# A change to a kernel

A Trainium2 kernel in raw Bass. Each change is traced through the code before it is run; then its result is given, and at the end why.

## The inputs

The reference program's inputs, by name, type and shape:

~~~text
r_dense_proj: float32 [2048, 128]
ids: int32 [2048, 26]
tbl_0: float32 [125000, 128]
tbl_1: float32 [1250, 128]
tbl_2: float32 [12500, 128]
tbl_3: float32 [1000, 128]
tbl_4: float32 [1250, 128]
tbl_5: float32 [12500, 128]
tbl_6: float32 [12500, 128]
tbl_7: float32 [12500, 128]
tbl_8: float32 [1000, 128]
tbl_9: float32 [1250, 128]
tbl_10: float32 [1000, 128]
tbl_11: float32 [12500, 128]
tbl_12: float32 [1000, 128]
tbl_13: float32 [1250, 128]
tbl_14: float32 [1000, 128]
tbl_15: float32 [1000, 128]
tbl_16: float32 [1250, 128]
tbl_17: float32 [12500, 128]
tbl_18: float32 [1250, 128]
tbl_19: float32 [12500, 128]
tbl_20: float32 [1250, 128]
tbl_21: float32 [1000, 128]
tbl_22: float32 [12500, 128]
tbl_23: float32 [1250, 128]
tbl_24: float32 [1250, 128]
tbl_25: float32 [1250, 128]
W_top1: float32 [607, 512]
b_top1: float32 [512]
W_top2: float32 [512, 256]
b_top2: float32 [256]
W_top3: float32 [256, 1]
~~~

## The kernel

This version passes the check below. Lines that stand in the diff are not repeated here, as marked.

~~~python
from contextlib import ExitStack
import concourse.bass as bass
from concourse import mybir
F32 = mybir.dt.float32
F32R = mybir.dt.float32r
I32 = mybir.dt.int32
ACT = mybir.ActivationFunctionType
ALU = mybir.AluOpType
P = 128
# ... lines 10 to 16 stand in the diff
KP = ROWS_HOT // KT
NH, NC = len(HOT), len(COLD)
# ... lines 19 to 25 stand in the diff
GG = 4
STEPS = GT // GG
NPAIR = NV * (NV - 1) // 2
ZK = 3
ZP = NPAIR // ZK
H1, H2 = 512, 256
# ... lines 32 to 37 stand in the diff
SLOTS = (0,) + tuple(1 + t for t in HOT) + tuple(1 + t for t in COLD)
def pair_rows():
    rows = []
    for m in range(1, NV):
        for n in range(m):
            a, b = sorted((SLOTS[n], SLOTS[m]))
# ... lines 44 to 53 stand in the diff
        def sb(name, shape, dt=F32):
            return ctx.enter_context(nc.sbuf_tensor(name, shape, dt))
        def sem(name):
            return ctx.enter_context(nc.semaphore(name))
        ident = sb("ident", [P, P])
# ... lines 59 to 65 stand in the diff
        rows = sb("rows", [P, 2, NC, D])
        X = sb("X", [P, TILES, P * NS])
        G = sb("G", [P, NV, GROUPS])
        Zt = sb("Zt", [P, J, NPAIR])
        dense_x = sb("dense_x", [P, CHUNK])
        dense_m = sb("dense_m", [P, CHUNK])
        z_hi = sb("z_hi", [P, ZK + 1, PAIR], F32R)
        z_lo = sb("z_lo", [P, ZK + 1, PAIR], F32R)
        w1_hi = sb("w1_hi", [P, ZK + 1, H1], F32R)
        w1_lo = sb("w1_lo", [P, ZK + 1, H1], F32R)
        w2_sb = sb("w2_sb", [P, M1, H2])
        w3_sb = sb("w3_sb", [P, M2])
        b1_sb = sb("b1_sb", [P, M1])
# ... lines 79 to 87 stand in the diff
        ps_hot = ctx.enter_context(nc.psum_tensor("ps_hot", [P, 512], F32))
# ... lines 89 to 94 stand in the diff
        ids_used = sem("ids_used")
        hot_loaded = [sem(f"hot_loaded_{q}") for q in range(NH)]
        slots_free = sem("slots_free")
        w1_loaded = sem("w1_loaded")
        small_loaded = sem("small_loaded")
        dense_x_loaded = sem("dense_x_loaded")
        dense_m_loaded = sem("dense_m_loaded")
        ident_zero = sem("ident_zero")
        ident_ready = sem("ident_ready")
        pad_ready = sem("pad_ready")
        iota_ready = sem("iota_ready")
        row_no_ready = sem("row_no_ready")
        hot_hi_ready = sem("hot_hi_ready")
        hot_ready = sem("hot_ready")
        wd_ready = sem("wd_ready")
        w_hi_ready = sem("w_hi_ready")
        w_ready = sem("w_ready")
        onehot_ready = sem("onehot_ready")
        onehot_used = sem("onehot_used")
        hot_in_x = sem("hot_in_x")
        dense_in_x = sem("dense_in_x")
        xt_done = sem("xt_done")
        xt_in_x = sem("xt_in_x")
# ... lines 118 to 124 stand in the diff
        zd_ready = sem("zd_ready")
        h1_done = sem("h1_done")
        h1_ready = sem("h1_ready")
        h2_done = sem("h2_done")
# ... lines 129 to 148 stand in the diff
                sp.dma_start(hot_raw(q)[0:KP, :], hot_tables[q].rearrange("(p k) d -> p (k d)", k=KT)
# ... lines 150 to 201 stand in the diff
            def gather_tile(c, t, first):
                k = TILES * c + t
                r = t % 2
                for q in range(NC):
                    if q % GB == 0 and not (first and t < 2):
                        pool.wait_ge(xt_done, TB * (k - 2) + q // GB + 1)
                    if q == 0:
                        pool.wait_ge(idx_loaded[t], 16 * (c + 1))
                    if q % GB == 0 and not first:
                        pool.sem_inc(slots_free, 1)
                    pool.indirect_dma_start(rows[:, r, q, :], None, cold_tables[q],
                                            bass.IndirectOffsetOnAxis(ap=idx_sb[:, t, q:q + 1], axis=0)
                                            ).then_inc(gathered[r][q // GB], 16)
            def chunk(c, first, last):
                for t in range(TILES):
                    if first and t == 0:
                        gather_tile(c, t, first)
                        pool.memset(ident[:, :], 0.0).then_inc(ident_zero, 1)
                        pool.wait_ge(ident_zero, 1)
                        pool.affine_select(out=ident[:, :], in_=ident[:, :], compare_op=ALU.not_equal, fill=1.0,
                                           base=0, pattern=[[-1, P]], channel_multiplier=1).then_inc(ident_ready, 1)
                    else:
                        gather_tile(c, t, first)
            chunk(0, True, False)
            with pool.Fori(1, CHUNKS - 1) as c:
                chunk(c, False, False)
            chunk(CHUNKS - 1, False, True)
        @block.tensor
        def _(pe):
            def hot_step(pair, half):
                q, part = half // 2, half % 2
                n = NH * pair + q
                pe.wait_ge(onehot_ready, HALVES * pair + half + 1)
                if part == 0:
                    pe.wait_ge(hot_in_x, n)
                for k in range(HALF):
                    for w in (tab_hi, tab_lo):
                        last = nc.tensor.matmul(ps_hot[:, 0:PAIR], w[0:KP, q, part * HALF + k, :],
                                                onehot[0:KP, part, k, :],
                                                start=(part == 0 and k == 0 and w is tab_hi),
                                                stop=(part == 1 and k == HALF - 1 and w is tab_lo))
                last.then_inc(onehot_used, 1)
# ... lines 244 to 255 stand in the diff
                bank = b % 2
                if b == 0:
                    pe.wait_ge(hot_in_x, NH * (2 * c + t // 2 + 1))
                    pe.wait_ge(dense_in_x, 2 * (2 * c + t // 2 + 1))
                    pe.wait_ge(xt_in_x, TB * (k + 1))
                if not first_use:
                    pe.wait_ge(gram_in_g, STEPS * k + b - 1)
                for i in range(GG):
                    at = (GG * b + i) * J * NS
                    four = X[:, t, at:at + J * NS]
# ... lines 266 to 303 stand in the diff
                    pe.wait_ge(zd_ready, U + 1)
                    if i >= 2:
                        pe.wait_ge(h1_ready, M1 * U + i - 1)
                    cols = slice(i * P, (i + 1) * P)
                    for k in (ZK, 0, 1, 2):
                        kp = P if k == ZK else ZP
                        last = three_passes(ps_m[:, bank, 0:PAIR],
                                            lambda r: w1_hi[0:r, k, cols], lambda r: w1_lo[0:r, k, cols],
                                            lambda r: z_hi[0:r, k, :], lambda r: z_lo[0:r, k, :],
                                            kp, k == ZK, k == ZK - 1)
                    last.then_inc(h1_done, 1)
                elif what == "h2":
                    pe.wait_ge(h1_ready, M1 * U + M1)
                    cols = slice(i * P, (i + 1) * P)
                    for k in range(M1):
                        last = nc.tensor.matmul(ps_m[:, bank, 0:PAIR], w2_sb[:, k, cols], h1[:, k, :],
                                                start=(k == 0), stop=(k == M1 - 1))
                    last.then_inc(h2_done, 1)
                else:
                    pe.wait_ge(h2_ready, M2 * U + M2)
                    for k in range(M2):
                        last = nc.tensor.matmul(ps_m[0:1, bank, 0:PAIR], w3_sb[:, k:k + 1], h2[:, k, :],
# ... lines 326 to 331 stand in the diff
                        gram_step(c, t, b, first and t == 0 and b < 2)
                        turn = b - (STEPS - TB)
                        if turn >= 0 and not (last and t == TILES - 1):
                            if t == TILES - 1:
                                turn_step(c + 1, 0, turn, False)
                            else:
# ... lines 338 to 346 stand in the diff
                hot_step(0, half)
            pe.wait_ge(ident_ready, 1)
            for b in range(TB):
                turn_step(0, 0, b, b < 2)
            pe.wait_ge(pad_ready, 1)
            chunk(0, True, False)
            pe.wait_ge(w_ready, 1)
            pe.wait_ge(small_loaded, 64)
# ... lines 355 to 363 stand in the diff
                return X[:, 2 * h:2 * h + 2, :].rearrange("p t (s n) -> p t s n", n=NS)
            def hot_evac(c, h, pair, q):
                act.wait_ge(onehot_used, HALVES * pair + 2 * q + 2)
                if q == 0:
                    act.wait_ge(dense_x_loaded, 16 * (c + 1))
                    for t in range(2):
                        nc.scalar.copy(
                            pair_in_x(c, h)[:, t, :, 0].rearrange("p (g j) -> p g j", j=J),
                            dense_x[:, :].rearrange("p (j g) -> p g j", j=J)[:, GT * (2 * h + t):GT * (2 * h + t + 1), :])\
                          .then_inc(dense_in_x, 1)
                nc.scalar.copy(pair_in_x(c, h)[:, :, :, 1 + q],
# ... lines 375 to 383 stand in the diff
                g0 = GT * t + GG * b
                for j in range(J):
                    q = slice(32 * j, 32 * j + 32)
                    last = nc.scalar.copy(
# ... lines 388 to 401 stand in the diff
                    nc.scalar.activation(h1[:, i, :], ps_m[:, bank, 0:PAIR], ACT.Relu, bias=b1_sb[:, i:i + 1]
                                         ).then_inc(h1_ready, 1)
                elif what == "h2":
                    act.wait_ge(h2_done, M2 * U + i + 1)
# ... lines 406 to 411 stand in the diff
                    for b in range(STEPS):
                        s = STEPS * (t % 2) + b
                        gram_evac(c, t, b)
                        turn = b - (STEPS - TB)
                        if turn >= 0 and not (last and t == TILES - 1):
                            if t == TILES - 1:
                                turn_evac(c + 1, 0, turn)
                            else:
                                turn_evac(c, t + 1, turn)
                        half = hot_half(s)
                        if half is not None and half % 2 == 1 and not (last and t >= 2):
                            if t >= 2:
# ... lines 424 to 431 stand in the diff
                               ).then_inc(hot_hi_ready, 1)
            for q in range(NH):
                hot_evac(0, 0, 0, q)
            act.wait_ge(w1_loaded, 32)
            nc.scalar.copy(w1_hi[0:ZP, 0:ZK, :], w1_raw[0:ZP, 0:ZK, :]).then_inc(w_hi_ready, 1)
            act.wait_ge(wd_ready, 1)
            nc.scalar.copy(w1_hi[:, ZK, :], w1_raw[:, ZK, :]).then_inc(w_hi_ready, 1)
            act.wait_ge(small_loaded, 64)
            for b in range(TB):
                turn_evac(0, 0, b)
            act.wait_ge(w_ready, 1)
            chunk(0, True, False)
# ... lines 444 to 520 stand in the diff
            nc.vector.tensor_tensor(w1_raw[:, ZK, :], w1_raw[:, ZK, :], w1_raw[:, ZK + 1, :], ALU.add).then_inc(wd_ready, 1)
            dve.wait_ge(w_hi_ready, 1)
            nc.vector.tensor_tensor(w1_lo[0:ZP, 0:ZK, :], w1_raw[0:ZP, 0:ZK, :], w1_hi[0:ZP, 0:ZK, :], ALU.subtract)
# ... lines 524 to 537 stand in the diff
    from concourse.bass_utils import run_bass_kernel_spmd
    a = {n: np.asarray(v) for n, v in inputs.items()}
    ids = a["ids"].reshape(CHUNKS, J, TILES, GT, NT)
    idx = np.ascontiguousarray(ids[..., list(COLD)].transpose(3, 1, 0, 2, 4)).reshape(P, CHUNKS * TILES, NC)
    ids_rows = np.ascontiguousarray(ids[..., list(HOT)].transpose(0, 4, 2, 3, 1)).reshape(CHUNKS, NH, 2, PAIR)
    ids_rows = np.ascontiguousarray(ids_rows.transpose(0, 2, 1, 3)).reshape(2 * CHUNKS, NH, PAIR)
    w1 = a["W_top1"]
    arrays = {
        "idx": idx,
        "ids_rows": ids_rows,
        "dense_t": np.ascontiguousarray(a["r_dense_proj"].T),
        "w1_pairs": np.ascontiguousarray(w1[np.array(pair_rows())]),
        "w1_dense": np.ascontiguousarray(np.concatenate([w1[0:D], w1[D + NPAIR:]])),
        "b1": a["b_top1"], "w2": a["W_top2"], "b2": a["b_top2"], "w3": a["W_top3"],
    }
    for t in HOT + COLD:
        arrays[f"tbl_{t}"] = a[f"tbl_{t}"]
    nc = bacc.Bacc("TRN2", target_bir_lowering=False, num_devices=1)
    ap = {n: nc.dram_tensor(n, v.shape, mybir.dt.from_np(v.dtype), kind="ExternalInput").ap()
          for n, v in arrays.items()}
    out = nc.dram_tensor("out", (BATCH, 1), F32, kind="ExternalOutput").ap()
    dlrm_kernel(nc, ap["idx"], ap["ids_rows"], ap["dense_t"], [ap[f"tbl_{t}"] for t in HOT],
                [ap[f"tbl_{t}"] for t in COLD], ap["w1_pairs"], ap["w1_dense"], ap["b1"], ap["w2"], ap["b2"],
                ap["w3"], out)
    r = run_bass_kernel_spmd(nc, [arrays], core_ids=[0])
    return r.results[0]["out"]
~~~

## The check

Each version is built for the chip and then run in the instruction-level simulator with its race detector on. The run must end, and the outputs must be finite and agree with the reference within bounds. A version can fail by a data race, a semaphore race, a deadlock, NaN or inf, wrong values, a read of memory that it has not written, or a refusal by the build. The simulator fills memory that was never written with NaN and refuses most reads of bytes that still belong to an earlier tile. The race detector takes semaphore waits and drains, with what follows from them, as order. Queue order serves between TensorE's matmuls and transposes, except in the row-tile case below; on another engine it does not order a compute instruction's write after an earlier compute instruction's read, whatever the distance. It also counts as data races, when nothing orders them, two engines on one PSUM bank and 32-partition quadrant, reads included; two matmuls from different row tiles of one tiling mode into one bank and quadrant; and two Pool instructions in which different Q7 cores both read or both write the same 16 partitions, the cores being counted from each operand's start partition. A wait on an engine's compute instruction covers its earlier compute instructions. Most reads of SBUF or PSUM bytes last written under another tensor's name are refused, padding included.

## Change 1, to the kernel above

~~~diff
--- before.py
+++ after.py
@@ -10,7 +10,7 @@
 BATCH, D = 2048, 128
 NT = 26
 NV = NT + 1
-HOT = (3, 8, 10, 12, 14, 15)
+HOT = (3, 8, 10, 12, 14, 15, 21)
 COLD = tuple(t for t in range(NT) if t not in HOT)
 ROWS_HOT = 1000
 KT = 8
@@ -19,7 +19,8 @@
 CHUNK, TILES, PAIR = 512, 4, 256
 CHUNKS = BATCH // CHUNK
 GB = 4
-TB = NC // GB
+STEP_TABLES = [range(q, min(q + GB, NC)) for q in range(0, NC, GB)]
+TB = len(STEP_TABLES)
 J = 4
 GROUPS = CHUNK // J
 GT = GROUPS // TILES
@@ -32,6 +33,7 @@
 M1, M2 = H1 // P, H2 // P
 TRI = [range(m, min(m + 4, NV)) for m in range(1, NV, 4)]
 NTRI = len(TRI)
+TRI_EVEN, TRI_ODD = (NTRI + 1) // 2, NTRI // 2
 NS = 32
 HALF = KT // 2
 HALVES = 2 * NH
@@ -44,10 +46,30 @@
             rows.append(D + a * NV - a * (a + 1) // 2 + b - a - 1)
     return rows
 def hot_half(s):
-    return 3 * (s // 4) + s % 4 if s % 4 < 3 else None
-MLP_AT = {1: ("z", 0), 2: ("z", 1), 3: ("z", 2), 5: ("h1", 0), 7: ("h1", 1), 9: ("h1", 2),
-          11: ("h1", 3), 13: ("h2", 0), 14: ("h2", 1), 15: ("y", 0)}
-MLP_ITEMS = list(MLP_AT.values())
+    return 7 * (s // 8) + s % 8 if s % 8 < 7 else None
+MLP_ITEMS = [("z", 0), ("z", 1), ("z", 2), ("h1", 0), ("h1", 1), ("h1", 2), ("h1", 3),
+             ("h2", 0), ("h2", 1), ("y", 0)]
+SPREAD = (1, 2, 3, 5, 7, 9, 11, 13, 14, 15)
+def mlp_plan(last):
+    plan = {s: [] for s in range(TILES * STEPS)}
+    if not last:
+        for u in range(2):
+            for s, item in zip(SPREAD, MLP_ITEMS):
+                plan[2 * STEPS * u + s].append((u, *item))
+    else:
+        for u in range(2):
+            for s, item in zip((0, 1, 1, 2, 3, 4, 5, 6, 7, 8), MLP_ITEMS):
+                plan[STEPS * u + s].append((u, *item))
+        plan[2 * STEPS].append(("triangle", None, None))
+        for s, item in zip((2, 3, 4, 5, 7, 9, 11, 13, 14, 15), MLP_ITEMS):
+            plan[2 * STEPS + s].append(("half 0", *item))
+    return plan
+NOTHING = {s: [] for s in range(TILES * STEPS)}
+def unit_of(c, unit):
+    if unit in (0, 1):
+        return 2 * (c - 1) + unit, slice(2 * unit, 2 * unit + 2), slice(0, GROUPS), c
+    h = int(unit[-1])
+    return 2 * (CHUNKS - 1) + h, slice(0, J), slice(h * GROUPS // 2, (h + 1) * GROUPS // 2), CHUNKS + h
 def dlrm_kernel(nc, idx, ids_rows, dense_t, hot_tables, cold_tables, w1_pairs, w1_dense, b1, w2, b2, w3, out):
     ctx = ExitStack()
     with ctx:
@@ -59,7 +81,7 @@
         row_no_i = sb("row_no_i", [P, KT], I32)
         row_no = sb("row_no", [P, KT])
         idx_sb = sb("idx_sb", [P, TILES, NC], I32)
-        ids_b = sb("ids_b", [P, NH, PAIR], I32)
+        ids_b = sb("ids_b", [P, 2, PAIR], I32)
         tab_hi = sb("tab_hi", [P, NH, KT, D], F32R)
         tab_lo = sb("tab_lo", [P, NH, KT, D], F32R)
         onehot = sb("onehot", [P, 2, HALF, PAIR], F32R)
@@ -79,9 +101,9 @@
         b2_sb = sb("b2_sb", [P, M2])
         h1 = sb("h1", [P, M1, PAIR])
         h2 = sb("h2", [P, M2, PAIR])
-        y_sb = sb("y_sb", [1, CHUNK])
+        y_sb = sb("y_sb", [1, PAIR])
         def hot_raw(q):
-            return X[:, 2 + q // 3, (q % 3) * KT * D:(q % 3 + 1) * KT * D]
+            return X[:, 2 + q // 4, (q % 4) * KT * D:(q % 4 + 1) * KT * D]
         g_flat = G[:, :, :].rearrange("p m g -> p (m g)")
         w1_raw = g_flat[:, 0:(ZK + 2) * H1].rearrange("p (k n) -> p k n", k=ZK + 2)
         ps_ids = ctx.enter_context(nc.psum_tensor("ps_ids", [P, 2, PAIR], F32))
@@ -89,6 +111,17 @@
         ps_xt = ctx.enter_context(nc.psum_tensor("ps_xt", [P, 2, GB * P], F32))
         ps_g = ctx.enter_context(nc.psum_tensor("ps_g", [P, 2, 512], F32))
         ps_m = ctx.enter_context(nc.psum_tensor("ps_m", [P, 2, 512], F32))
+        def dense_of(unit, js, gs):
+            src = dense_m if unit in (0, 1) else dense_x
+            return src[:, :].rearrange("p (j g) -> p j g", j=J)[:, js, gs]
+        def by_member(z, js):
+            return z[:, ZK, :].rearrange("p (j g) -> p j g", j=js.stop - js.start)
+        def pack_triangle(copy, i, gn):
+            for o, m in enumerate(TRI[i]):
+                off = m * (m - 1) // 2
+                last = copy(Zt[0:gn, :, off:off + m],
+                            ps_m[0:gn, i % 2, o * P:(o + 1) * P].rearrange("p (j n) -> p j n", j=J)[:, :, 0:m])
+            return last
         idx_loaded = [sem(f"idx_loaded_{t}") for t in range(TILES)]
         gathered = [[sem(f"gathered_{r}_{b}") for b in range(TB)] for r in range(2)]
         ids_loaded = [sem(f"ids_loaded_{h}") for h in range(2)]
@@ -118,7 +151,8 @@
         gram_done = sem("gram_done")
         gram_in_g = sem("gram_in_g")
         tri_done = sem("tri_done")
-        zt_ready = sem("zt_ready")
+        zt_even = sem("zt_even")
+        zt_odd = sem("zt_odd")
         z_done = sem("z_done")
         z_hi_ready = sem("z_hi_ready")
         z_ready = sem("z_ready")
@@ -129,20 +163,34 @@
         h2_ready = sem("h2_ready")
         y_done = sem("y_done")
         y_ready = sem("y_ready")
-        stored = [sem(f"stored_{u}") for u in range(2)]
+        y_free = sem("y_free")
+        stored = sem("stored")
         block = ctx.enter_context(nc.Block())
         @block.sync
         def _(sp):
-            def load_ids(pair, h):
-                sp.dma_start(ids_b[0:KP, 3 * h:3 * h + 3, :],
-                             ids_rows[bass.ds(pair, 1), 3 * h:3 * h + 3, :].broadcast_to([KP, 3, PAIR])
-                             ).then_inc(ids_loaded[h], 16)
-            def store(chunk, u):
-                sp.dma_start(out[bass.ds(chunk * CHUNK + u * PAIR, PAIR), :].rearrange("s o -> o s"),
-                             y_sb[0:1, u * PAIR:(u + 1) * PAIR]).then_inc(stored[u], 16)
+            def load_ids(c, m):
+                pair, q = 2 * c + m // NH, m % NH
+                if isinstance(c, int) and 2 * NH * c + m < 2:
+                    pass
+                else:
+                    sp.wait_ge(ids_used, 2 * NH * c + m - 1)
+                sp.dma_start(ids_b[0:KP, m % 2:m % 2 + 1, :],
+                             ids_rows[bass.ds(pair, 1), q:q + 1, :].broadcast_to([KP, 1, PAIR])
+                             ).then_inc(ids_loaded[m % 2], 16)
+            def store(c, unit):
+                U, js, gs, _ = unit_of(c, unit)
+                sp.wait_ge(y_ready, U + 1)
+                chunk_no = c - 1 if unit in (0, 1) else CHUNKS - 1
+                rows_out = out[bass.ds(chunk_no * CHUNK, CHUNK), :].rearrange("(j g) o -> o j g", j=J)
+                sp.dma_start(rows_out[:, js, gs],
+                             y_sb[0:1, :].rearrange("o (j g) -> o j g", j=js.stop - js.start)).then_inc(stored, 16)
+                sp.wait_ge(stored, 16 * (U + 1))
+                sp.sem_inc(y_free, 1)
             def load_idx(k, t):
                 sp.dma_start(idx_sb[:, t, :], idx[:, bass.ds(k, 1), :].rearrange("p o q -> p (o q)")
                              ).then_inc(idx_loaded[t], 16)
+            def load_dense_x(c):
+                sp.dma_start(dense_x[:, :], dense_t[:, bass.ds(c * CHUNK, CHUNK)]).then_inc(dense_x_loaded, 16)
             for t in range(TILES):
                 load_idx(t, t)
             for q in range(NH):
@@ -150,52 +198,54 @@
                              ).then_inc(hot_loaded[q], 16)
                 if q < 2:
                     load_ids(0, q)
-            sp.dma_start(dense_x[:, :], dense_t[:, 0:CHUNK]).then_inc(dense_x_loaded, 16)
+            load_dense_x(0)
+            sp.sem_inc(y_free, 1)
+            for m in range(2, 5):
+                load_ids(0, m)
             sp.dma_start(w1_raw[0:ZP, 0:ZK, :], w1_pairs.rearrange("(k p) n -> p k n", p=ZP)).then_inc(w1_loaded, 16)
             sp.dma_start(w1_raw[:, ZK:ZK + 2, :], w1_dense.rearrange("(k p) n -> p k n", p=P)).then_inc(w1_loaded, 16)
+            load_ids(0, 5)
             sp.dma_start(w2_sb[:, :, :], w2.rearrange("(k p) n -> p k n", p=P)).then_inc(small_loaded, 16)
+            load_ids(0, 6)
             sp.dma_start(w3_sb[:, :], w3.rearrange("(k p) o -> p (k o)", p=P), allow_slow_non_contiguous=True).then_inc(small_loaded, 16)
             sp.dma_start(b1_sb[:, :], b1.rearrange("(k p) -> p k", p=P), allow_slow_non_contiguous=True).then_inc(small_loaded, 16)
             sp.dma_start(b2_sb[:, :], b2.rearrange("(k p) -> p k", p=P), allow_slow_non_contiguous=True).then_inc(small_loaded, 16)
-            for h in range(2):
-                sp.wait_ge(ids_used, 3 * h + 3)
-                load_ids(1, h)
+            for m in range(NH, NH + 2):
+                load_ids(0, m)
             def next_idx(c, t):
                 sp.wait_ge(xt_done, TB * (TILES * c + t + 1))
                 load_idx(TILES * (c + 1) + t, t)
             def chunk(c, first, last):
-                if not last:
-                    next_idx(c, 0)
-                    sp.wait_ge(dense_in_x, 4 * c + 4)
-                    sp.dma_start(dense_x[:, :], dense_t[:, bass.ds((c + 1) * CHUNK, CHUNK)]).then_inc(dense_x_loaded, 16)
-                    for h in range(2):
-                        sp.wait_ge(ids_used, NH * (2 * c + 1) + 3 * h + 3)
-                        load_ids(2 * c + 2, h)
-                    next_idx(c, 1)
+                for i in range(2 * NH if not last else NH - 2):
+                    load_ids(c, NH + 2 + i)
+                    if not last:
+                        if i == 1:
+                            next_idx(c, 0)
+                        if i == 3:
+                            sp.wait_ge(dense_in_x, 4 * c + 4)
+                            load_dense_x(c + 1)
+                        if i == 5:
+                            next_idx(c, 1)
+                        if i == 8 and not first:
+                            store(c, 0)
+                        if i == 9:
+                            next_idx(c, 2)
+                        if i == 10:
+                            if not first:
+                                sp.wait_ge(zd_ready, 2 * c)
+                            sp.dma_start(dense_m[:, :], dense_t[:, bass.ds(c * CHUNK, CHUNK)]).then_inc(dense_m_loaded, 16)
+                        if i == 12:
+                            next_idx(c, 3)
                 if not first:
-                    sp.wait_ge(y_ready, 2 * c - 1)
-                    store(c - 1, 0)
-                if not last:
-                    next_idx(c, 2)
-                    for h in range(2):
-                        sp.wait_ge(ids_used, NH * (2 * c + 2) + 3 * h + 3)
-                        load_ids(2 * c + 3, h)
-                    next_idx(c, 3)
-                if not first:
-                    sp.wait_ge(zd_ready, 2 * c)
-                sp.dma_start(dense_m[:, :], dense_t[:, bass.ds(c * CHUNK, CHUNK)]).then_inc(dense_m_loaded, 16)
-                if not first:
-                    sp.wait_ge(y_ready, 2 * c)
-                    store(c - 1, 1)
+                    if last:
+                        store(c, 0)
+                    store(c, 1)
             chunk(0, True, False)
             with sp.Fori(1, CHUNKS - 1) as c:
                 chunk(c, False, False)
             chunk(CHUNKS - 1, False, True)
-            for u in range(2):
-                sp.wait_ge(y_ready, 2 * CHUNKS - 1 + u)
-                store(CHUNKS - 1, u)
-            for u in range(2):
-                sp.wait_ge(stored[u], 16 * CHUNKS)
+            store(CHUNKS, "half 0")
+            store(CHUNKS, "half 1")
         @block.gpsimd
         def _(pool):
             pool.iota(row_no_i[:, :], pattern=[[1, KT]], base=0, channel_multiplier=KT).then_inc(iota_ready, 1)
@@ -244,12 +294,11 @@
             def turn_step(c, t, b, first_use):
                 bank = (TB * t + b) % 2
                 done = TB * (TILES * c + t) + b
-                pe.wait_ge(gathered[t % 2][b], 16 * GB * (2 * c + t // 2 + 1))
+                pe.wait_ge(gathered[t % 2][b], 16 * len(STEP_TABLES[b]) * (2 * c + t // 2 + 1))
                 if not first_use:
                     pe.wait_ge(xt_in_x, done - 1)
-                for i in range(GB):
-                    last = nc.tensor.transpose(ps_xt[:, bank, i * P:(i + 1) * P], rows[:, t % 2, GB * b + i, :],
-                                               ident[:, :])
+                for i, q in enumerate(STEP_TABLES[b]):
+                    last = nc.tensor.transpose(ps_xt[:, bank, i * P:(i + 1) * P], rows[:, t % 2, q, :], ident[:, :])
                 last.then_inc(xt_done, 1)
             def gram_step(c, t, b, first_use):
                 k = TILES * c + t
@@ -266,38 +315,37 @@
                     last = nc.tensor.matmul(ps_g[:, bank, i * J * NV:(i + 1) * J * NV], four,
                                             four.rearrange("p (j n) -> p j n", n=NS)[:, :, 0:NV], start=True, stop=True)
                 last.then_inc(gram_done, 1)
-            def triangle(c, first):
-                pe.wait_ge(gram_in_g, STEPS * TILES * (c + 1))
+            def triangle(units, runs, gs, grams):
+                pe.wait_ge(gram_in_g, grams)
                 for i, ms in enumerate(TRI):
                     if i >= 2:
-                        pe.wait_ge(zt_ready, NTRI * c + i - 1)
-                    elif not first:
-                        if i == 0:
-                            pe.wait_ge(h2_ready, M2 * 2 * c)
-                        else:
-                            pe.wait_ge(y_ready, 2 * c)
+                        pe.wait_ge((zt_even, zt_odd)[i % 2], (TRI_EVEN, TRI_ODD)[i % 2] * runs + i // 2)
+                    elif units is not None:
+                        pe.wait_ge((h2_ready, y_ready)[i], (M2, 1)[i] * units)
                     for o, m in enumerate(ms):
-                        last = nc.tensor.transpose(ps_m[:, i % 2, o * P:(o + 1) * P], G[:, m, :], ident[:, :])
+                        last = nc.tensor.transpose(ps_m[0:gs.stop - gs.start, i % 2, o * P:(o + 1) * P], G[:, m, gs],
+                                                   ident[:, :])
                     last.then_inc(tri_done, 1)
             def three_passes(acc, w_hi, w_lo, x_hi, x_lo, rows_k, start, stop):
                 nc.tensor.matmul(acc, w_hi(rows_k), x_hi(rows_k), start=start, stop=False)
                 nc.tensor.matmul(acc, w_hi(rows_k), x_lo(rows_k), start=False, stop=False)
                 return nc.tensor.matmul(acc, w_lo(rows_k), x_hi(rows_k), start=False, stop=stop)
-            def mlp_item(c, u, what, i):
-                U = 2 * (c - 1) + u
-                n = MLP_ITEMS.index((what, i))
-                bank = n % 2
+            def mlp_item(c, unit, what, i):
+                U, js, gs, runs = unit_of(c, unit)
+                bank = MLP_ITEMS.index((what, i)) % 2
+                gn = gs.stop - gs.start
                 if what == "z":
-                    pe.wait_ge(zt_ready, NTRI * c)
-                    if i == 0 and u == 1:
+                    pe.wait_ge(zt_even, TRI_EVEN * runs)
+                    pe.wait_ge(zt_odd, TRI_ODD * runs)
+                    if i == 0 and unit == 1:
                         pe.wait_ge(h2_ready, M2 * U)
-                    elif i == 1 and u == 1:
+                    elif i == 1 and unit == 1:
                         pe.wait_ge(y_ready, U)
                     elif i == 2:
                         pe.wait_ge(z_ready, ZK * U + 1)
-                    for jj in range(2):
-                        last = nc.tensor.transpose(ps_m[0:ZP, bank, jj * P:(jj + 1) * P],
-                                                   Zt[:, 2 * u + jj, i * ZP:(i + 1) * ZP], ident[:, :])
+                    for jj, j in enumerate(range(js.start, js.stop)):
+                        last = nc.tensor.transpose(ps_m[0:ZP, bank, jj * gn:(jj + 1) * gn],
+                                                   Zt[0:gn, j, i * ZP:(i + 1) * ZP], ident[0:gn, 0:gn])
                     last.then_inc(z_done, 1)
                 elif what == "h1":
                     pe.wait_ge(z_ready, ZK * U + ZK)
@@ -326,6 +374,7 @@
                                                 start=(k == 0), stop=(k == M2 - 1))
                     last.then_inc(y_done, 1)
             def chunk(c, first, last):
+                plan = mlp_plan(last) if not first else NOTHING
                 for t in range(TILES):
                     for b in range(STEPS):
                         s = STEPS * (t % 2) + b
@@ -338,9 +387,15 @@
                                 turn_step(c, t + 1, turn, False)
                         if hot_half(s) is not None and not (last and t >= 2):
                             hot_step(2 * c + 1 + t // 2, hot_half(s))
-                        if not first and s in MLP_AT:
-                            mlp_item(c, t // 2, *MLP_AT[s])
-                triangle(c, first)
+                        for unit, what, i in plan[STEPS * t + b]:
+                            if unit == "triangle":
+                                triangle(2 * c, c, slice(0, GROUPS // 2), STEPS * TILES * c + STEPS * TILES // 2)
+                            else:
+                                mlp_item(c, unit, what, i)
+                if last:
+                    triangle(2 * c + 1, c + 1, slice(GROUPS // 2, GROUPS), STEPS * TILES * (c + 1))
+                else:
+                    triangle(None if first else 2 * c, c, slice(0, GROUPS), STEPS * TILES * (c + 1))
             for half in range(HALVES):
                 if half % 2 == 0:
                     pe.wait_ge(hot_ready, half // 2 + 1)
@@ -355,9 +410,8 @@
             with pe.Fori(1, CHUNKS - 1) as c:
                 chunk(c, False, False)
             chunk(CHUNKS - 1, False, True)
-            for u in range(2):
-                for what, i in MLP_ITEMS:
-                    mlp_item(CHUNKS, u, what, i)
+            for what, i in MLP_ITEMS:
+                mlp_item(CHUNKS, "half 1", what, i)
         @block.scalar
         def _(act):
             def pair_in_x(c, h):
@@ -375,9 +429,10 @@
                                ps_hot[:, 0:PAIR].rearrange("p (t s) -> p t s", t=2)).then_inc(hot_in_x, 1)
             def turn_evac(c, t, b):
                 act.wait_ge(xt_done, TB * (TILES * c + t) + b + 1)
-                n0 = 1 + NH + GB * b
-                nc.scalar.copy(X[:, t, :].rearrange("p (s n) -> p s n", n=NS)[:, :, n0:n0 + GB],
-                               ps_xt[:, (TB * t + b) % 2, :].rearrange("p (n s) -> p s n", n=GB)).then_inc(xt_in_x, 1)
+                n0, nq = 1 + NH + GB * b, len(STEP_TABLES[b])
+                nc.scalar.copy(X[:, t, :].rearrange("p (s n) -> p s n", n=NS)[:, :, n0:n0 + nq],
+                               ps_xt[:, (TB * t + b) % 2, 0:nq * P].rearrange("p (n s) -> p s n", n=nq)
+                               ).then_inc(xt_in_x, 1)
             def gram_evac(c, t, b):
                 k = TILES * c + t
                 act.wait_ge(gram_done, STEPS * k + b + 1)
@@ -388,14 +443,19 @@
                         G[q, :, g0:g0 + GG],
                         ps_g[q, b % 2, 0:GG * J * NV].rearrange("p (i m) -> p m i", i=GG)[:, NV * j:NV * (j + 1), :])
                 last.then_inc(gram_in_g, 1)
-            def mlp_item(c, u, what, i):
-                U = 2 * (c - 1) + u
+            def triangle(runs, gn):
+                for i in range(1, NTRI, 2):
+                    act.wait_ge(tri_done, NTRI * runs + i + 1)
+                    pack_triangle(nc.scalar.copy, i, gn).then_inc(zt_odd, 1)
+            def mlp_item(c, unit, what, i):
+                U, js, gs, _ = unit_of(c, unit)
                 bank = MLP_ITEMS.index((what, i)) % 2
                 if what == "z":
                     act.wait_ge(z_done, ZK * U + i + 1)
                     if i == 0:
-                        act.wait_ge(dense_m_loaded, 16 * c)
-                        nc.scalar.copy(z_hi[:, ZK, :], dense_m[:, u * PAIR:(u + 1) * PAIR]).then_inc(z_hi_ready, 1)
+                        if unit in (0, 1):
+                            act.wait_ge(dense_m_loaded, 16 * c)
+                        nc.scalar.copy(by_member(z_hi, js), dense_of(unit, js, gs)).then_inc(z_hi_ready, 1)
                     nc.scalar.copy(z_hi[0:ZP, i, :], ps_m[0:ZP, bank, 0:PAIR]).then_inc(z_hi_ready, 1)
                 elif what == "h1":
                     act.wait_ge(h1_done, M1 * U + i + 1)
@@ -406,6 +466,7 @@
                     nc.scalar.activation(h2[:, i, :], ps_m[:, bank, 0:PAIR], ACT.Relu, bias=b2_sb[:, i:i + 1]
                                          ).then_inc(h2_ready, 1)
             def chunk(c, first, last):
+                plan = mlp_plan(last) if not first else NOTHING
                 if not first:
                     act.wait_ge(tri_done, NTRI * c)
                 for t in range(TILES):
@@ -424,8 +485,12 @@
                                 hot_evac(c + 1, 0, 2 * c + 2, half // 2)
                             else:
                                 hot_evac(c, 1, 2 * c + 1, half // 2)
-                        if not first and s in MLP_AT:
-                            mlp_item(c, t // 2, *MLP_AT[s])
+                        for unit, what, i in plan[STEPS * t + b]:
+                            if unit == "triangle":
+                                triangle(c, GROUPS // 2)
+                            else:
+                                mlp_item(c, unit, what, i)
+                triangle(c + 1 if last else c, GROUPS // 2 if last else GROUPS)
             for q in range(NH):
                 act.wait_ge(hot_loaded[q], 16)
                 nc.scalar.copy(tab_hi[0:KP, q, :, :].rearrange("p k d -> p (k d)"), hot_raw(q)[0:KP, :]
@@ -444,77 +509,76 @@
             with act.Fori(1, CHUNKS - 1) as c:
                 chunk(c, False, False)
             chunk(CHUNKS - 1, False, True)
-            for u in range(2):
-                for what, i in MLP_ITEMS:
-                    mlp_item(CHUNKS, u, what, i)
+            for what, i in MLP_ITEMS:
+                mlp_item(CHUNKS, "half 1", what, i)
         @block.vector
         def _(dve):
-            def make_onehot(pair, half):
+            def make_onehot(c, odd, half):
+                pair = 2 * c + odd
                 q, part = half // 2, half % 2
                 done = HALVES * pair + half
+                slot = (NH * odd + q) % 2
                 if part == 0:
-                    h = q // 3
-                    dve.wait_ge(ids_loaded[h], 16 * (pair + 1))
-                    nc.vector.tensor_copy(ps_ids[0:KP, q % 2, :], ids_b[0:KP, q, :]).then_inc(ids_used, 1)
+                    dve.wait_ge(ids_loaded[slot], 16 * (NH * c + (NH * odd + q) // 2 + 1))
+                    nc.vector.tensor_copy(ps_ids[0:KP, slot, :], ids_b[0:KP, slot, :]).then_inc(ids_used, 1)
                     dve.wait_ge(ids_used, NH * pair + q + 1)
                 if not (isinstance(pair, int) and done < 2):
                     dve.wait_ge(onehot_used, done - 1)
                 for k in range(HALF):
                     kk = part * HALF + k
-                    last = nc.vector.tensor_scalar(onehot[0:KP, part, k, :], ps_ids[0:KP, q % 2, :],
+                    last = nc.vector.tensor_scalar(onehot[0:KP, part, k, :], ps_ids[0:KP, slot, :],
                                                    row_no[0:KP, kk:kk + 1], None, ALU.is_equal)
                 last.then_inc(onehot_ready, 1)
-            def triangle(c):
-                for i, ms in enumerate(TRI):
-                    dve.wait_ge(tri_done, NTRI * c + i + 1)
-                    for o, m in enumerate(ms):
-                        off = m * (m - 1) // 2
-                        last = nc.vector.tensor_copy(
-                            Zt[:, :, off:off + m],
-                            ps_m[:, i % 2, o * P:(o + 1) * P].rearrange("p (j n) -> p j n", j=J)[:, :, 0:m])
-                    last.then_inc(zt_ready, 1)
-            def mlp_item(c, u, what, i):
-                U = 2 * (c - 1) + u
+            def triangle(runs, gn):
+                for i in range(0, NTRI, 2):
+                    dve.wait_ge(tri_done, NTRI * runs + i + 1)
+                    pack_triangle(nc.vector.tensor_copy, i, gn).then_inc(zt_even, 1)
+            def mlp_item(c, unit, what, i):
+                U, js, gs, _ = unit_of(c, unit)
                 bank = MLP_ITEMS.index((what, i)) % 2
                 if what == "z":
                     if i == 0:
                         dve.wait_ge(z_hi_ready, (ZK + 1) * U + 1)
-                        nc.vector.tensor_tensor(z_lo[:, ZK, :], dense_m[:, u * PAIR:(u + 1) * PAIR], z_hi[:, ZK, :],
+                        nc.vector.tensor_tensor(by_member(z_lo, js), dense_of(unit, js, gs), by_member(z_hi, js),
                                                 ALU.subtract).then_inc(zd_ready, 1)
                     dve.wait_ge(z_hi_ready, (ZK + 1) * U + 2 + i)
                     nc.vector.tensor_tensor(z_lo[0:ZP, i, :], ps_m[0:ZP, bank, 0:PAIR], z_hi[0:ZP, i, :],
                                             ALU.subtract).then_inc(z_ready, 1)
                 elif what == "y":
                     dve.wait_ge(y_done, U + 1)
-                    dve.wait_ge(stored[u], 16 * (c - 1))
-                    nc.vector.tensor_copy(y_sb[0:1, u * PAIR:(u + 1) * PAIR], ps_m[0:1, bank, 0:PAIR]
+                    dve.wait_ge(y_free, U + 1)
+                    nc.vector.tensor_copy(y_sb[0:1, :], ps_m[0:1, bank, 0:PAIR]
                                           ).then_inc(y_ready, 1)
             def chunk(c, first, last):
+                plan = mlp_plan(last) if not first else NOTHING
                 for t in range(TILES):
                     for b in range(STEPS):
                         s = STEPS * (t % 2) + b
                         half = hot_half(s)
                         if half is not None and not (last and t >= 2):
-                            pair = 2 * c + 1 + t // 2
+                            nxt = (c, 1) if t < 2 else (c + 1, 0)
                             if half + 1 < HALVES:
-                                make_onehot(pair, half + 1)
+                                make_onehot(*nxt, half + 1)
                             elif not (last and t >= 1):
-                                make_onehot(pair + 1, 0)
-                        if not first and s in MLP_AT:
-                            mlp_item(c, t // 2, *MLP_AT[s])
-                triangle(c)
+                                make_onehot(c + 1, t // 2, 0)
+                        for unit, what, i in plan[STEPS * t + b]:
+                            if unit == "triangle":
+                                triangle(c, GROUPS // 2)
+                            else:
+                                mlp_item(c, unit, what, i)
+                triangle(c + 1 if last else c, GROUPS // 2 if last else GROUPS)
             dve.wait_ge(iota_ready, 1)
             nc.vector.tensor_copy(row_no[:, :], row_no_i[:, :]).then_inc(row_no_ready, 1)
             dve.wait_ge(row_no_ready, 1)
             for q in range(NH):
                 if q < 2:
-                    make_onehot(0, q)
+                    make_onehot(0, 0, q)
                 dve.wait_ge(hot_hi_ready, q + 1)
                 nc.vector.tensor_tensor(tab_lo[0:KP, q, :, :].rearrange("p k d -> p (k d)"), hot_raw(q)[0:KP, :],
                                         tab_hi[0:KP, q, :, :].rearrange("p k d -> p (k d)"),
                                         ALU.subtract).then_inc(hot_ready, 1)
             for half in range(2, HALVES):
-                make_onehot(0, half)
+                make_onehot(0, 0, half)
             dve.wait_ge(hot_ready, NH)
             nc.vector.memset(X[:, :, :].rearrange("p t (s n) -> p t s n", n=NS)[:, :, :, NV:NS], 0.0).then_inc(pad_ready, 1)
             dve.wait_ge(w1_loaded, 32)
@@ -524,14 +588,13 @@
             dve.wait_ge(w_hi_ready, 2)
             dve.wait_ge(wd_ready, 1)
             nc.vector.tensor_tensor(w1_lo[:, ZK, :], w1_raw[:, ZK, :], w1_hi[:, ZK, :], ALU.subtract).then_inc(w_ready, 1)
-            make_onehot(1, 0)
+            make_onehot(0, 1, 0)
             chunk(0, True, False)
             with dve.Fori(1, CHUNKS - 1) as c:
                 chunk(c, False, False)
             chunk(CHUNKS - 1, False, True)
-            for u in range(2):
-                for what, i in MLP_ITEMS:
-                    mlp_item(CHUNKS, u, what, i)
+            for what, i in MLP_ITEMS:
+                mlp_item(CHUNKS, "half 1", what, i)
 def kernel(**inputs):
     import numpy as np
     import concourse.bacc as bacc
~~~

### Trace

Step 1. Hunks in order.
- `HOT` gains table 21: NH=7, NC=19, HALVES=14.
- `STEP_TABLES` gives 0-3, 4-7, 8-11, 12-15, 16-18; TB stays 5.
- `TRI_EVEN, TRI_ODD` are 4 and 3 (NTRI=7).
- `hot_half` gets a new formula; `mlp_plan` and `unit_of` replace `MLP_AT`.
- `ids_b` becomes two slots, `y_sb` one PAIR; `hot_raw` packs four tables per X tile.
- New helpers; `zt_ready` splits into `zt_even`/`zt_odd`; `stored` becomes one semaphore with `y_free`.
- SP: per-table id loads, reordered chunk, new stores.
- PE: turn steps of uneven length, triangle with group range, half units.
- ACT: odd triangle packs; DVE: even packs, slot-based one-hot.

Step 2. Space. Per partition: ident 512, row numbers 64, idx_sb 304, ids_b 2048, tab_hi/lo 57344, onehot 8192, rows 19456, X 65536, G 13824, Zt 5616, dense 4096, z 8192, w1 16384, w2 4096, w3/b1/b2 32, h1 4096, h2 2048, y_sb 1024. The sum is 212864 bytes. The Trainium skill's SBUF page gives 224 KiB less 16 KiB scratch, about 208 KiB = 212992. Rounding each tensor up to 32 bytes adds 96, giving 212960. It fits with 32 to 128 bytes left; any constants the builder allocates are not shown. PSUM: 1+1+2+2+2 = 8 banks, unchanged.

Step 3. `hot_raw`: q=6 gives X tile 3, columns 2048:3072; q=3 gives tile 2, 3072:4096. In bounds and disjoint. Can an X write hit them early? The pad memset follows `dve.wait_ge(hot_ready, NH)`; ACT's writes to tiles 2 and 3 follow PE work that waited for `hot_ready` up to 7 in the prologue.

Step 4. Cold turns. For b=4, three gathers give 48 per use, and `16 * len(STEP_TABLES[b])` asks 48. Destination columns are n0=1+7+16=24, 24:27, ending at NV=27; the PSUM source is 0:384, exactly what was transposed. The gather's `xt_done` wait still uses five steps.

Step 5. Ids. Let M=14c+m. Slot m%2 is consistent because 14 is even. The load waits `ids_used` >= M-1, so the copy of M-2 is finished. DVE asks `16 * (NH * c + (NH * odd + q) // 2 + 1)`: M=7 asks 64, the fourth odd load; M=14 asks 128, the eighth even load. Loads run 0,1 / 2-4 / 5 / 6 / 7,8, then 9-22 per chunk, so the next chunk begins at 23; the last does 9-13. None is skipped or doubled, and two loads never share a slot semaphore in flight.

Does the copy into `ps_ids` overwrite a slot still being read? The one-hot before it, done=2M-1, waited `onehot_used` >= 2M-2, covering both halves of M-2. That wait closes it without DVE queue order.

Step 6. Hot halves. s=0..6 gives 0..6, s=8..14 gives 7..13. PE uses half h while DVE makes h+1, waiting for h-1. After half 13, `make_onehot(c + 1, t // 2, 0)` names pair 2c+2 for t=1 and 2c+3 for t=3. Both are correct.

Step 7. SP is serial; can it block DVE? DVE copies m=9 at step 3, 10 at 5, 11 at 8, 12 at 10, 13 at 12, 14 at 14, 15 at 17, 16 at 19, 17 at 21, 18 at 24, 19 at 26, 20 at 28, 21 at 30. Load i=8 (m=17) needs copy 15, then `store(c, 0)` needs y of step 15; the withheld load 18 is needed only at step 24. At i=9 tile 2's turn ended at step 15; i=10 needs zd of step 17; i=12 needs tile 3's turn of step 23, and load 21, already issued, serves step 30. The final `store(c, 1)` needs y of step 31, with 22 already issued; the next chunk's m=9 is needed at its step 3. No cycle appears.

Prologue: load 4 needs copy 2, hence PE half 2, hence `hot_in_x` >= 1, hence dense_x, issued earlier. Loads 7 and 8 need copies 5 and 6, made before DVE waits for w1.

Last chunk: load 13 needs copy 11, made at step 8 before DVE's y there. Then stores U=4, 5, 6, 7 follow.

Step 8. `y_sb`. y(U) waits `y_free` >= U+1. The first increment serves U=0, and each store adds one after `stored` reaches 16(U+1). One store is in flight, so neither semaphore can be met by a mixed count, and the reused buffer is free.

Step 9. Plans. Ordinary chunks match the old `MLP_AT`. In the last chunk unit 0 (U=4) ends at step 8 before unit 1's z 0; unit 1 ends at step 16 before `triangle`; half 0 (U=6) uses 18-31; half 1 (U=7) follows. Two z items at step 1: z 2 writes bank 0 after `z_ready` >= 3U+1, from DVE's step 0. z 1 of unit 1 waits `y_ready` >= 5, whose copy needs only the store of U=3.

Step 10. Triangles and banks. Runs 0-2 are ordinary; run 3 asks gram_in_g 96+16=112, groups 0-63; run 4 asks 128. Units 6 and 7 gate `h2_ready` at 12 and 14 and `y_ready` at 6 and 7, the last readers of banks 0 and 1. Inside a run, i=2 asks even 4r+1, i=3 asks odd 3r+1, up to i=6 asking 4r+3. ACT reads only bank 1 and DVE only bank 0, each behind `tri_done` 7r+i+1. Zt columns of different m are disjoint; rewriting Zt follows tri_done, which PE reaches after earlier z transposes. Could z read before both packers finish? `zt_even` and `zt_odd` are each waited for the whole run.

ACT writes G groups 64 upward while PE transposes 0:64; the columns are disjoint.

Step 11. Half shapes. G[:, m, gs] is [128,64], so the output is [64,128] in `ps_m[0:64]`. z transposes contract 64 rows with `ident[0:gn, 0:gn]`, output 117 by 4×64=256 columns. All start at partition 0, so no second row tile arises. Column j*64+g matches `by_member`, `dense_of`, and the store's `[:, js, gs]`. `dense_x` still holds chunk 3: the last chunk issues no load, and ACT waited for it in `hot_evac`; DVE is ordered by `z_hi_ready`.

Is dense_m overwritten early? zd_ready >= 2c covers both units of chunk c. The loads reach 16c before use.

Step 12. z_hi, z_lo, h1, h2 reuse: each write waits on a PE increment issued after the earlier matmuls, and the PSUM page states matmuls complete in program order.

Step 13. Weighing: no ordering or index fault was found. Builder allocations are unseen; the space margin is the main remaining risk, with H its form. The riskiest new access is ACT packing Zt from bank 1 beside DVE on bank 0, closed by the separate `zt_even`/`zt_odd` waits in PE. The forecast is a pass.

Verdict before the run: it passes the check (chance of passing: 79 in 100).

### Result

The version was refused by the build.

~~~text
AssertionError: ran out of SBUF while allocating tensor y_sb (dt.float32[1, 256]); need 1024B, have 896B (base=228448, top=229344)
  line 622, in kernel: dlrm_kernel(nc, ap["idx"], ap["ids_rows"], ap["dense_t"], [ap[f"tbl_{t}"] for t in HOT],
  line 104, in dlrm_kernel: y_sb = sb("y_sb", [1, PAIR])
  line 77, in sb: return ctx.enter_context(nc.sbuf_tensor(name, shape, dt))
~~~

## Trying a fix

The build refuses `y_sb`: it needs 1024 bytes, 896 remain between base=228448 and top=229344, so 128 are missing. The trace's tensors before it sum to 211840, or 211936 rounded to 32; with 16384 scratch that is 228320, so the base is 128 higher, likely builder allocations, and the top is 32 below 229376. The seventh table set this off: it adds 8192 bytes to each of `tab_hi` and `tab_lo`, against smaller savings. The repair here drops `y_sb`'s own space. `h1` is read last by the h2 matmuls, before `y_done`, and is float32, so its last row block can hold y on partition 0. ACT must then not rewrite that block before the previous store ends, which `y_free` reports. Merging only `w3_sb`, `b1_sb` and `b2_sb` would save 64 bytes, too few.

~~~diff
--- before.py
+++ after.py
@@ -102,5 +102,5 @@
         h1 = sb("h1", [P, M1, PAIR])
         h2 = sb("h2", [P, M2, PAIR])
-        y_sb = sb("y_sb", [1, PAIR])
+        y_sb = h1[0:1, M1 - 1, :]
         def hot_raw(q):
             return X[:, 2 + q // 4, (q % 4) * KT * D:(q % 4 + 1) * KT * D]
@@ -460,4 +460,6 @@
                 elif what == "h1":
                     act.wait_ge(h1_done, M1 * U + i + 1)
+                    if i == M1 - 1:
+                        act.wait_ge(y_free, U + 1)
                     nc.scalar.activation(h1[:, i, :], ps_m[:, bank, 0:PAIR], ACT.Relu, bias=b1_sb[:, i:i + 1]
                                          ).then_inc(h1_ready, 1)
~~~

Allocation now ends at 228448, below 229344. DVE writes y behind `y_done`, after PE's reads of `h1`; ACT rewrites the block only after store U-1. The new wait could deadlock, but SP stores at i=8 and needs DVE only up to step 17, before h1 3 at step 27; in the last chunk store 4 precedes step 13 and store 5 step 27. The remaining risk is a fault in the large change that the allocation error hid. Chance of passing: 83 in 100.

The patched version passed the check.

The run confirms that the build now fits and that the added `y_free` wait deadlocks nothing; the patched version was not run on a chip. The patch cures the space fault. It gives up a buffer of y's own: ACT's last `h1` block waits for the previous store, and DVE's own `y_free` wait becomes redundant. The cause's "8192 bytes to each" is false: each table grows by 4096, 8192 together. The forecast leaves out h1 3 at step 11, which needs the previous chunk's `store(c, 1)`.

## Why change 1 failed

The deciding rule is the builder's: each tensor must fit whole between the end of what is already allocated and the top of the region. The Trainium skill's SBUF page gives the usable space after the DMA scratch only approximately. The change gives back 4096 bytes in `ids_b`, 1024 each in `rows` and `y_sb`, and 16 in `idx_sb`, so it grows the total by 2032. The earlier total, 210832, protected these lines.

On a chip. The build refuses this version, so no program exists and nothing reaches a chip.

The trace in hindsight. Step 2 went wrong. Its sum and its 96 for rounding are right, but it closed with "It fits with 32 to 128 bytes left", treating 208 KiB = 212992 as an exact limit. The Trainium skill's SBUF page writes "≈208 KiB usable", and a margin of 32 bytes cannot rest on an approximation.

The step itself noted that "any constants the builder allocates are not shown", yet left that uncounted. What the printed code did show was the size of the risk: the unrounded total left 128 bytes for every alignment and reservation together, while the kernel before the change had 2160 by the same count. Step 13 ranked space as the main risk and named H, but still gave a pass 79.

Step 7 also misstates one link, harmlessly: copy 2 follows the one-hot of half 3, which waits for `onehot_used` >= 2, that is PE halves 0 and 1, so load 4 needs neither PE half 2 nor `hot_in_x` >= 1. The counts in steps 5 and 8 hold. The patched version's pass agrees with the order they describe, but its `y_sb` shares `h1`, so it does not test the separate buffer of step 8.

To carry over. When a change enlarges resident SBUF tables until the total comes within a few hundred bytes of the skill's approximate 208 KiB, count that margin as unproven, since rounding and small reservations come out of it.
